# A change to a kernel

A Trainium2 kernel in raw Bass. Each change is traced through the code before it is run; then its result is given, and at the end why.

## The inputs

From the reference program:

~~~python
kernel_name = 'mk_gnn_preln_d2_gnn_r8_91cdb6'
~~~

The reference program's inputs, by name, type and shape:

~~~text
x: float32 [6250, 128]
src: int32 [206250]
dst: int32 [206250]
edge_attr_50: float32 [206250, 50]
edge_type_3: int32 [206250]
node_type_3: int32 [6250]
L0_gnn_emb_table: float32 [3, 128]
L0_gnn_W: float32 [3, 128, 128]
L0_gnn_att_src: float32 [3, 128]
L0_gnn_att_dst: float32 [3, 128]
L0_gnn_bias: float32 [3, 128]
L1_gnn_fW1: float32 [50, 128]
L1_gnn_fb1: float32 [128]
L1_gnn_fW2: float32 [128, 128]
L1_gnn_fb2: float32 [128]
L1_gnn_dW: float32 [128, 128]
L1_gnn_db: float32 [128]
L1_gnn_uW1: float32 [128, 128]
L1_gnn_ub1: float32 [128]
L1_gnn_uW2: float32 [128, 128]
L1_gnn_ub2: float32 [128]
~~~

## The kernel

This version passes the check below. Parts that the changes do not touch are left out, as marked.

~~~python
import numpy as np
import concourse.bass as bass
from concourse import mybir
from contextlib import ExitStack
N, D, NT, RBF = 6250, 128, 3, 50
E = 206250
P = 128
CH = 6
UE = CH * P
SL = 6
NU = -(-E // (UE * SL)) * SL
TURNS = NU // SL
UNITS = -(-E // UE)
REST = UNITS - (TURNS - 1) * SL
REST_CH = -(-(E - (UNITS - 1) * UE) // P)
# ... lines 16 to 18 left out
G = 7
TILES = -(-N // P)
GROUPS = TILES // G
GN = G * P
NP = TILES * P
NW = NP + W
# ... lines 25 to 32 left out
HALVES = ((0, 4), (4, G))
assert TILES % G == 0 and TQ <= P and GN // 2 <= 512
# ... lines 35 to 40 left out
class Held:
    def __init__(self, nc, ctx):
        sb = lambda name, shape, dt=fp32: ctx.enter_context(nc.sbuf_tensor(name, shape, dt))
# ... lines 44 to 60 left out
        self.first_x = self.plan[:, :, :].rearrange("p u c -> p (u c)")[:, 0:GN].rearrange("p (t f) -> p t f", t=G)
# ... lines 62 to 73 left out
def prepare(nc, h, a, acc, state, typ, table, project, sources):
    with ExitStack() as ctx:
        sb = lambda name, shape, dt=fp32: ctx.enter_context(nc.sbuf_tensor("pr_" + name, shape, dt))
        pb = lambda name, n=1024: ctx.enter_context(nc.psum_tensor("pr_" + name, [P, n], fp32))
        sem = lambda name: ctx.enter_context(nc.semaphore("pr_" + name))
# ... lines 79 to 86 left out
        nt_i = sb("nt_i", [PIECES, 2, GN], i32)
        nt1h = [sb(f"nt1h{s}", [PIECES, GN], bf16) for s in range(2)]
# ... lines 89 to 92 left out
        x_in, nt_in, out_done = ([sem(f"{k}{s}") for s in range(n)] for k, n in (("x_in", 3), ("nt_in", 2), ("out_done", 2)))
# ... lines 94 to 98 left out
        def part(k):
            a0, a1 = HALVES[k]
            return a0 * P, a1 * P
        def pieces(g):
            return enumerate(HALVES if g == GROUPS - 1 else ((0, G),), g + 1)
        @block.sync
        def _(sp):
            def types(g):
                sp.dma_start(nt_i[:, g % 2, :], a["node_type_3"][0:1, g * GN:(g + 1) * GN].to_broadcast([PIECES, GN])).then_inc(nt_in[g % 2], 16)
            def load_x(g):
                sp.dma_start(x[:, g, :, :], a["x"][g, :, :, :]).then_inc(x_in[g % 3], 16)
            def store(g):
                for n, (a0, a1) in pieces(g):
                    sp.wait_ge(s_feat, n)
                    sp.wait_ge(s_as, n)
                    sp.dma_start(table[g * GN + a0 * P:g * GN + a1 * P, :].rearrange("(t p) r -> p t r", p=P),
                                 rows[:, g % SLOTS, a0:a1, :]).then_inc(out_done[g > 0], 16)
# ... lines 116 to 149 left out
            sp.wait_ge(out_done[0], 16)
            sp.wait_ge(out_done[1], 16 * GROUPS)
        @block.gpsimd
        def _(pool):
# ... lines 154 to 161 left out
            for k, pad in enumerate((state[0:64, :, NP:NW], acc[:, :, NP:NW])):
# ... lines 163 to 178 left out
        def _(pe):
# ... lines 180 to 188 left out
            def turn(g):
                for n, (a0, a1) in pieces(g):
# ... lines 191 to 193 left out
                    for t in range(a0, a1):
                        last = nc.tensor.transpose(ps_x[:, t * P:(t + 1) * P], rows[:, g % SLOTS, t, 0:D], h.ident)
                    last.then_inc(s_turn, 1)
            def score_rows(g, k):
# ... lines 198 to 201 left out
                nc.tensor.matmul(ps_l[0:64, n0:n1], rows_w[:, :], acc[:, 0, g * GN + n0:g * GN + n1], start=True, stop=True).then_inc(s_row, 1)
            def back(g):
                if g:
                    pe.wait_ge(s_as, g)
                for k in range(2):
# ... lines 207 to 209 left out
                    for t in range(*HALVES[k]):
                        last = nc.tensor.transpose(ps_s[:, 8 * t:8 * t + 2 * NT], state[0:2 * NT, 0, g * GN + t * P:g * GN + (t + 1) * P],
# ... lines 212 to 238 left out
        def _(act):
            def targets(g):
                for k in range(2):
                    n0, n1 = part(k)
                    act.wait_ge(s_row, 2 * g + k + 1)
                    nc.scalar.copy(state[0:64, 0, g * GN + n0:g * GN + n1], ps_l[0:64, n0:n1]).then_inc(s_target, 1)
            def sources_of(g):
                for n, (a0, a1) in pieces(g):
                    act.wait_ge(s_back, n)
                    nc.scalar.copy(rows[:, g % SLOTS, a0:a1, D + 1:ROW],
                                   ps_s[:, 8 * a0:8 * a1].rearrange("p (t k) -> p t k", k=8)[:, :, NT:2 * NT]).then_inc(s_as, 1)
# ... lines 250 to 254 left out
            def normal(g):
                act.wait_ge(s_shift, g + 1)
                if g >= SLOTS:
                    act.wait_ge(out_done[0], 16)
# ... lines 259 to 276 left out
        def _(dve):
            def normalised(g):
                dve.wait_ge(s_relu, g + 1)
                dve.wait_ge(s_emb, g + 1)
                for n, (a0, a1) in pieces(g):
                    own = rows[:, g % SLOTS, a0:a1, 0:D]
                    nc.vector.tensor_tensor(own, own, ps_e[:, a0 * P:a1 * P].rearrange("p (t f) -> p t f", t=a1 - a0), ALU.add).then_inc(s_feat, 1)
            def turned(g):
                for n, (a0, a1) in pieces(g):
                    dve.wait_ge(s_turn, n)
                    nc.vector.tensor_copy(acc[:, 0, g * GN + a0 * P:g * GN + a1 * P], ps_x[:, a0 * P:a1 * P]).then_inc(s_xt, 1)
# ... lines 288 to 303 left out
            def split_embeddings():
# ... lines 305 to 315 left out
                for k in range(2):
                    dve.wait_ge(s_pieces, 5 + k)
                    nc.vector.scalar_tensor_tensor(out=piece[2][:, :], in0=piece[k][:, :], scalar=h.third[0:PIECES, k:k + 1], in1=piece[2][:, :],
                                                   op0=ALU.mult, op1=ALU.add).then_inc(s_pieces, 1)
            def weights():
# ... lines 321 to 324 left out
                nc.vector.tensor_tensor(rows_w[:, 32:32 + NT], rows_w[:, 0:NT], rows_w[:, NT:2 * NT], ALU.add).then_inc(s_score, 1)
# ... lines 326 to 334 left out
            def windows():
# ... lines 336 to 341 left out
                nc.vector.tensor_scalar(h.narrow[:, :], h.wide[:, :], -1.0, 1.0, ALU.mult, ALU.add)
                nc.vector.tensor_scalar(h.passes[:, :], h.wide[:, :], PASSES - 1.0, 1.0, ALU.mult, ALU.add).then_inc(s_steps, 1)
# ... lines 344 to 363 left out
def start_pass(nc, dve, h, r, steps, key_ready, begun, bank, typ=None, less_key=None):
# ... lines 365 to 370 left out
    link(nc.vector.tensor_scalar(base, h.ubase[:, :], h.narrow[:, :], h.sweep[:, :], ALU.mult, ALU.add))
    nc.vector.tensor_copy(h.base_i[:, :], base)
    link(nc.vector.tensor_tensor(rel, h.dst[:, :, :], base.unsqueeze(2).to_broadcast([P, NU, CH]), ALU.subtract))
    link(nc.vector.scalar_tensor_tensor(out=h.sweep[:, :], in0=h.wide[:, :], scalar=float(W), in1=h.sweep[:, :], op0=ALU.mult, op1=ALU.add))
    link(nc.vector.tensor_scalar(h.key[:, :, :], rel, -0.5, None, ALU.is_gt))
    link(nc.vector.scalar_tensor_tensor(out=h.key[:, :, :], in0=rel, scalar=W - 0.5, in1=h.key[:, :, :], op0=ALU.is_lt, op1=ALU.mult))
    if typ is not None:
        link(nc.vector.scalar_tensor_tensor(out=rel, in0=typ[:, :, :], scalar=float(W), in1=rel, op0=ALU.mult, op1=ALU.add))
    link(nc.vector.scalar_tensor_tensor(out=rel, in0=rel, scalar=1.0, in1=h.key[:, :, :], op0=ALU.add, op1=ALU.mult))
    if typ is None:
# ... lines 381 to 383 left out
    if less_key is not None:
        nc.vector.tensor_scalar(less_key, rel, -1.0, -STEP, ALU.add, ALU.mult).then_inc(key_ready, 1)
    else:
        nc.vector.tensor_scalar(h.key[:, :, :], rel, -1.0, None, ALU.add).then_inc(key_ready, 1)
    dve.wait_ge(key_ready, r + 1)
    dve.sem_inc(begun, 1)
def bases(nc, engine, h, first, count):
    return nc.values_load_multi_w_load_instructions(h.base_i[0:1, bass.ds(first, count)], engines=[engine],
                                                    min_val=0, max_val=N,
                                                    skip_runtime_bounds_check_because="a destination is a node, a padding edge's is N")[1]
def turns(eng, body):
    body(0, True, SL)
    with eng.Fori(1, TURNS - 1) as i:
# ... lines 397 to 403 left out
def slot(unit):
    return unit % SL
# ... lines 406 to 414 left out
def carry_turns(eng, body):
    body(0, True, SL, 0)
    with eng.Fori(1, SPAN) as i:
        body(i, False, SL, 0)
    with eng.Fori(1, CARRIED) as t, eng.Fori(0, SPAN) as j:
        body(SPAN * t + j, False, SL, t, j)
    with eng.Fori(SPAN * CARRIED, TURNS - 1) as i:
# ... lines 422 to 428 left out
class Carry:
# ... lines 430 to 440 left out
    def collect(self, nc, sp, table, b, q):
        todo = range(q * P // (SPAN * LOADS), (q + 1) * P // (SPAN * LOADS))
        for first in range(todo[0], todo[-1] + 1, 8):
            part = range(first, min(first + 8, todo[-1] + 1))
            rows = nc.values_load_multi_w_load_instructions(
                self.lists[:, b, part[0]:part[-1] + 1], engines=[mybir.EngineType.SP], min_val=0, max_val=N - 1,
                skip_runtime_bounds_check_because="a source is a node")[1]
            for p, row in zip(part, rows):
                sp.dma_start(self.stage[p:p + 1, b, :], table[bass.ds(row, 1), :]).then_inc(self.rows_in, 16)
def load_indices(nc, sp, a, h, idx, idx_in, gathered, landed, carry, table, xg, xg_free, ahead=lambda r, i, v: None):
# ... lines 451 to 458 left out
    def deliver(r, t, b):
        sp.wait_ge(carry.rows_in, 16 * P * (r * CARRIED + t))
        sp.sem_inc(carry.turn, 1)
        sp.wait_ge(xg_free, r * UNITS + SPAN * t * SL + CARRY_SLOT + 1)
# ... lines 463 to 478 left out
    with sp.Fori(0, passes) as r:
# ... lines 480 to 482 left out
        with sp.Fori(0, CARRIED // 2 - 1) as p:
# ... lines 484 to 498 left out
def gather_units(pool, passes, table, xg, width, idx, idx_in, gathered, xg_free, pool_turn, carry):
    with pool.Fori(0, passes) as r:
        def turn(i, first, count, carried=None):
            for s in range(count):
                if s % LOAD == 0:
                    pool.wait_ge(idx_in[s // LOAD], 16 * (r * TURNS + i + 1))
                pool.wait_ge(xg_free, r * UNITS + (XS if first else i * SL + s + 1))
                pool.sem_inc(pool_turn, 1)
                taken = carried is not None and s == CARRY_SLOT
# ... lines 508 to 511 left out
        with pool.Fori(1, SPAN) as i:
            turn(i, False, SL)
        with pool.Fori(1, SPANS - 1) as t:
            turn(SPAN * t, False, SL, t)
            with pool.Fori(1, SPAN) as j:
                turn(SPAN * t + j, False, SL)
        turn(SPAN * CARRIED, False, SL, CARRIED)
        with pool.Fori(SPAN * CARRIED + 1, TURNS - 1) as i:
# ... lines 520 to 523 left out
def attention_edges(nc, h, a, acc, state, typ, table, project, sources):
    with ExitStack() as ctx:
        sb = lambda name, shape, dt=fp32: ctx.enter_context(nc.sbuf_tensor("ae_" + name, shape, dt))
        pb = lambda name, n=512: ctx.enter_context(nc.psum_tensor("ae_" + name, [P, n], fp32))
        sem = lambda name: ctx.enter_context(nc.semaphore("ae_" + name))
# ... lines 529 to 542 left out
        ps_y = project.ring[:, 0:1024]
# ... lines 544 to 546 left out
        scores = ps_y[:, :].rearrange("p (h k) -> p h k", h=2)[:, :, 0:HALF]
# ... lines 548 to 578 left out
        def _(act):
            nc.scalar.copy(acc[:, 1:NT, 0:NP], acc[:, 0, 0:NP].unsqueeze(1).to_broadcast([P, NT - 1, NP]))
            with act.Fori(0, pass_count(act, h)) as r:
# ... lines 582 to 586 left out
                def copy_sums(n, fresh):
                    if not fresh:
# ... lines 589 to 594 left out
                def raw(n, s, fresh):
                    if not fresh:
# ... lines 597 to 607 left out
                def turn(i, first, count):
                    for s in range(count):
                        n = r * UNITS + i * SL + s + 1
# ... lines 611 to 623 left out
                n = (r + 1) * UNITS
                last, before = slot(UNITS - 1), slot(UNITS - 2)
# ... lines 626 to 637 left out
        def _(pe):
# ... lines 639 to 641 left out
            with pe.Fori(0, pass_count(pe, h)) as r:
                def sums(n, s, chunks, fresh, count=CH):
                    if 0 in chunks:
                        pe.wait_ge(s_e, n)
                        if not fresh:
                            pe.wait_ge(s_by_key, n - 1)
                    for c in chunks:
                        last = nc.tensor.matmul(ps_k[0:KEYS, 0:D + 1], by_chunk[s % 3][:, c, :], xg[:, s % XS, c, 0:D + 1], start=(c == 0), stop=(c == count - 1))
                    if count - 1 in chunks:
                        last.then_inc(s_sum, 1)
                def back(n, fresh):
                    pe.wait_ge(s_by_key, n)
                    if not fresh:
# ... lines 655 to 660 left out
                def targets(n, base, fresh):
                    if not fresh:
# ... lines 663 to 672 left out
                def turn(i, first, count):
                    base = bases(nc, mybir.EngineType.PE, h, i * SL, count)
                    for s in range(count):
                        n = r * UNITS + i * SL + s + 1
# ... lines 677 to 679 left out
                        if lag3:
                            sums(n - 3, s - 3, range(0, CH // 2), first and s == 3)
# ... lines 682 to 684 left out
                        if lag3:
                            sums(n - 3, s - 3, range(CH // 2, CH), False)
# ... lines 687 to 692 left out
                n = (r + 1) * UNITS
                last, before = slot(UNITS - 1), slot(UNITS - 2)
                highest_row(n - 1)
                sums(n - 2, slot(UNITS - 3), range(CH), False)
# ... lines 697 to 700 left out
                sums(n - 1, before, range(CH), False)
                maxima(n, last)
                back(n - 1, False)
                sums(n, last, range(REST_CH), False, REST_CH)
# ... lines 705 to 711 left out
        def _(dve):
# ... lines 713 to 716 left out
            with dve.Fori(0, pass_count(dve, h)) as r:
# ... lines 718 to 721 left out
                def score(n, s, i, carried, j):
# ... lines 723 to 727 left out
                    nc.vector.tensor_reduce(out=sc[:, s % 2, :], in_=pick[:, :, :], op=ALU.add, axis=AX.X).then_inc(s_score, 1)
                def mask(n, s):
                    dve.wait_ge(s_raw, n)
                    nc.vector.scalar_tensor_tensor(out=scores, in0=off[:, s % 2, :, :].rearrange("p (h c) k -> p h (c k)", h=2), scalar=-1.0,
                                                   in1=scores, op0=ALU.mult, op1=ALU.add).then_inc(s_masked, 1)
                def leaky(n, s):
                    dve.wait_ge(s_upper, n)
                    nc.vector.scalar_tensor_tensor(out=by_half[s % 3], in0=scores, scalar=SLOPE, in1=upper[:, :].rearrange("p (h k) -> p h k", h=2),
                                                   op0=ALU.mult, op1=ALU.add).then_inc(s_leaky, 1)
# ... lines 737 to 751 left out
                def subtract(n, s):
                    dve.wait_ge(s_less, n)
                    nc.vector.tensor_tensor(by_chunk[s % 3], by_chunk[s % 3], less_max[s % 2].unsqueeze(1).to_broadcast([P, CH, KEYS]),
                                            ALU.add).then_inc(s_sub, 1)
                def scale(n, s, base, fresh, final):
                    win = bass.ds(base, W)
                    dve.wait_ge(s_rescale, n)
                    if not fresh:
# ... lines 760 to 764 left out
                def add_sums(n, base, final):
# ... lines 766 to 769 left out
                    nc.vector.tensor_tensor(acc[:, :, win], acc[:, :, win], kv(ps_a[:, 0:KEYS]), ALU.add)
                    nc.vector.tensor_tensor(state[64:65, :, win], state[64:65, :, win], kv(ps_a[64:65, KEYS:2 * KEYS]), ALU.add).then_inc(s_den, 1)
                def step(n, s, i, unit, base, stages, fresh, carried=None, j=0, late=0):
# ... lines 773 to 784 left out
                    if rescaled:
                        scale(n - 3, s - 3, base(3), fresh and s == 3, late > 1)
# ... lines 787 to 792 left out
                def turn(i, first, count, carried, j=0):
                    back = 0 if first else 4
                    base = bases(nc, mybir.EngineType.DVE, h, i * SL - back, count - 2 + back)
                    for s in range(count):
                        step(r * UNITS + i * SL + s + 1, s, i, i * SL + s, lambda k: base[s + back - k],
# ... lines 798 to 801 left out
                base = bases(nc, mybir.EngineType.DVE, h, UNITS - 4, 4)
                for q in range(4):
                    step((r + 1) * UNITS + q + 1, slot(UNITS) + q, None, None, lambda k: base[q + 4 - k], range(q + 1, 5), False, late=q + 1)
                dve.wait_ge(s_den, (r + 1) * UNITS)
            dve.sem_inc(merged, 1)
            dve.wait_ge(project.loaded, 48)
            for t in range(1, NT):
                nc.vector.tensor_tensor(project.bias[:, 0, :], project.bias[:, 0, :], project.bias[:, t, :], ALU.add).then_inc(project.summed, 1)
                dve.wait_ge(project.summed, t)
PAIRS = ((0, 1), (2, 3), (4, 5), (6,))
class Project:
    def __init__(self, nc, ctx):
        sb = lambda name, shape: ctx.enter_context(nc.sbuf_tensor("pj_" + name, shape, fp32))
# ... lines 815 to 820 left out
        self.loaded, self.summed, self.first_in, self.firsts, self.pairs, self.moved, self.spread, self.raised = (
            ctx.enter_context(nc.semaphore("pj_" + k)) for k in "loaded summed first_in firsts pairs moved spread raised".split())
# ... lines 823 to 837 left out
    def first(self, nc, acc, g, half):
        for k in range(*HALVES[half]):
# ... lines 840 to 852 left out
def part_counts():
    order = [(k, 0) for k in range(G)]
    order += [(g * G + k, t) for g in range(GROUPS) for run in RUNS for t in range(1, NT) for k in run]
    return {part: n + 1 for n, part in enumerate(order)}
def finish_attention(nc, h, a, acc, table, y, project, sources):
    with ExitStack() as ctx:
        sb = lambda name, shape, dt=fp32: ctx.enter_context(nc.sbuf_tensor("fa_" + name, shape, dt))
        pb = lambda name: ctx.enter_context(nc.psum_tensor("fa_" + name, [P, 1024], fp32))
        sem = lambda name: ctx.enter_context(nc.semaphore("fa_" + name))
# ... lines 862 to 866 left out
        ht = sb("ht", [P, GN])
        ps_h, ps_m = pb("ps_h"), pb("ps_m")
        ps_den = ps_m[:, 0:NT * TILES].rearrange("p (t j) -> p t j", t=NT)
        x_in, stored = ([sem(f"{k}{s}") for s in range(n)] for k, n in (("x_in", GROUPS), ("stored", 2)))
        (s_den, s_inverted, db_in, epsilon, s_bias, s_xb, s_scaled, s_part, s_stats, s_var,
         s_dev, s_inv, s_shift, s_relu, s_late, s_y, s_turned, s_ht, s_hd, s_hdc) = (sem(k) for k in (
# ... lines 873 to 878 left out
        def _(sp):
            def load_x(g):
                sp.dma_start(rows(g), a["x"][g, :, :, :]).then_inc(x_in[g], 16)
            def store(g, a0=0, a1=G, late=0):
                sp.wait_ge(s_hdc, g + 1 + late)
                sp.dma_start(table[g * GN + a0 * P:g * GN + a1 * P, :].rearrange("(t p) r -> p t r", p=P), hd[:, g % 2, a0:a1, :]).then_inc(stored[g % 2], 16)
# ... lines 885 to 892 left out
            for n, k in enumerate((1, 0)):
                store(GROUPS - 1, *HALVES[k], n)
# ... lines 895 to 897 left out
        def _(pool):
            def add_bias(g):
# ... lines 900 to 903 left out
                for a0, a1 in HALVES:
                    nc.gpsimd.tensor_tensor(rows(g)[:, a0:a1, :], rows(g)[:, a0:a1, :],
                                            project.bias[:, 0, :].unsqueeze(1).to_broadcast([P, a1 - a0, D]),
                                            ALU.add).then_inc(s_bias if g else s_xb, 1)
            def add_scaled(g):
                for k, (a0, a1) in enumerate(HALVES):
                    pool.wait_ge(s_bias, 2 * g - 1 + k)
                    pool.wait_ge(s_scaled, 2 * g - 1 + k)
                    nc.gpsimd.tensor_tensor(rows(g)[:, a0:a1, :], rows(g)[:, a0:a1, :], scaled[:, g % 2, a0:a1, :], ALU.add).then_inc(s_xb, 1)
            def add_relu(g):
                pool.wait_ge(s_relu, 2 * g + 2)
                nc.gpsimd.tensor_tensor(y[:, g, :, :], rows(g), relu[:, g % 2, :, :], ALU.add).then_inc(s_y, 1)
# ... lines 916 to 927 left out
        def _(pe):
            def first(g, k):
                if g == 1:
                    pe.wait_ge(s_part, max(parts[j, 0] for j in range(*HALVES[k])))
# ... lines 932 to 938 left out
            def turn(g, k):
                a0, a1 = HALVES[k]
# ... lines 941 to 946 left out
                for j in range(a0, a1):
                    last = nc.tensor.transpose(ps_h[:, j * P:(j + 1) * P], relu[:, g % 2, j, :], h.ident)
                last.then_inc(s_turned, 1)
            def messages(g, halves=(0, 1)):
                for n, k in enumerate(halves):
# ... lines 952 to 956 left out
                    for j in range(*HALVES[k]):
# ... lines 958 to 986 left out
        def _(act):
            def scale_first(g, k):
# ... lines 989 to 992 left out
                for j in range(*HALVES[k]):
# ... lines 994 to 998 left out
            for g in range(GROUPS):
# ... lines 1000 to 1006 left out
                if g > 1:
                    act.wait_ge(s_y, g - 1)
                order = (0, 1) if g < GROUPS - 1 else (1, 0)
                for a0, a1 in HALVES[:2 if g < GROUPS - 1 else 1]:
                    for j in range(a0, a1):
                        last = nc.scalar.activation(relu[:, g % 2, j, :], rows(g)[:, j, :], ACT.Relu, bias=shift[:, j:j + 1], scale=inv[:, j:j + 1])
                    last.then_inc(s_relu, 1)
                for n, k in enumerate(order):
                    a0, a1 = HALVES[k]
# ... lines 1016 to 1018 left out
                    nc.scalar.copy(ht[:, a0 * P:a1 * P], ps_h[:, a0 * P:a1 * P]).then_inc(s_ht, 1)
        @block.vector
        def _(dve):
            def combine(g, run, kinds=range(1, NT)):
                for t in kinds:
                    for k in run:
                        j = g * G + k
                        half = 1 if k < HALVES[0][1] else 2
# ... lines 1027 to 1034 left out
                        nc.vector.scalar_tensor_tensor(out=rows(g)[:, k, :], in0=project.part(j, t), scalar=r[:, t, j:j + 1], in1=rows(g)[:, k, :],
                                                       op0=ALU.mult, op1=ALU.add).then_inc(s_part, 1)
            def store_messages(g):
# ... lines 1038 to 1040 left out
                nc.vector.tensor_tensor(hd[:, g % 2, :, :], ps_m[:, 0:GN].rearrange("p (t f) -> p t f", t=G),
                                        db[:, :].unsqueeze(1).to_broadcast([P, G, D]), ALU.add).then_inc(s_hdc, 1)
            def late_rows(g):
                a0, a1 = HALVES[1]
                dve.wait_ge(s_y, g - 1)
                dve.wait_ge(s_shift, g + 1)
                for j in range(a0, a1):
                    last = nc.vector.tensor_scalar(relu[:, g % 2, j, :], rows(g)[:, j, :], inv[:, j:j + 1], shift[:, j:j + 1], ALU.mult, ALU.add)
                last.then_inc(s_late, 1)
                dve.wait_ge(s_late, 1)
                nc.vector.tensor_scalar(relu[:, g % 2, a0:a1, :], relu[:, g % 2, a0:a1, :], 0.0, None, ALU.max).then_inc(s_late, 1)
            def late_messages(g):
                dve.wait_ge(stored[g % 2], 16 * (g // 2))
                for n, k in enumerate((1, 0)):
                    a0, a1 = HALVES[k]
                    dve.wait_ge(s_hd, 2 * g + n + 1)
                    nc.vector.tensor_tensor(hd[:, g % 2, a0:a1, :], ps_m[:, a0 * P:a1 * P].rearrange("p (t f) -> p t f", t=a1 - a0),
                                            db[:, :].unsqueeze(1).to_broadcast([P, a1 - a0, D]), ALU.add).then_inc(s_hdc, 1)
            def group(g):
                for run in RUNS:
                    for k in run:
                        dve.wait_ge(s_part, parts[g * G + k, NT - 1])
                        last = nc.vector.bn_stats(stats[:, k, :], rows(g)[:, k, :])
                last.then_inc(s_stats, 1)
                dve.wait_ge(s_stats, g + 1)
                for j in range(G):
                    last = nc.vector.bn_aggr(moments[:, j, :], stats[:, j, :])
                last.then_inc(s_var, 1)
                if g == 0:
                    nc.vector.reciprocal(r[:, :, 2 * G:TILES], ps_den[:, :, 2 * G:TILES]).then_inc(s_inverted, 1)
                    dve.wait_ge(db_in, 16)
                    dve.wait_ge(s_inverted, 2)
                if g + 1 < GROUPS:
                    combine(g + 1, RUNS[0])
                dve.wait_ge(s_dev, g + 1)
                nc.vector.reciprocal(inv[:, :], dev[:, :]).then_inc(s_inv, 1)
                dve.wait_ge(s_inv, g + 1)
                nc.vector.scalar_tensor_tensor(out=shift[:, :], in0=moments[:, :, 0], scalar=-1.0, in1=inv[:, :],
                                               op0=ALU.mult, op1=ALU.mult).then_inc(s_shift, 1)
                if g == GROUPS - 1:
                    late_rows(g)
                if g:
                    store_messages(g - 1)
                if g + 1 < GROUPS:
                    for run in RUNS[1:]:
                        combine(g + 1, run)
            nc.vector.memset(eps[:, :], EPS).then_inc(epsilon, 1)
            dve.wait_ge(s_den, 1)
            nc.vector.reciprocal(r[:, :, 0:2 * G], ps_den[:, :, 0:2 * G]).then_inc(s_inverted, 1)
            dve.wait_ge(s_inverted, 1)
            combine(0, range(G), (0,))
            for run in RUNS:
                combine(0, run)
            for g in range(GROUPS):
                group(g)
            g = GROUPS - 1
            late_messages(g)
            dve.wait_ge(s_relu, 2 * g + 1)
            dve.wait_ge(s_late, 2)
            nc.vector.tensor_tensor(y[:, g, :, :], rows(g), relu[:, g % 2, :, :], ALU.add)
def convolution_edges(nc, h, a, acc, update, table, sources, project, y, out):
    with ExitStack() as ctx:
        sb = lambda name, shape, dt=fp32: ctx.enter_context(nc.sbuf_tensor("ce_" + name, shape, dt))
        pb = lambda name, n=1024: ctx.enter_context(nc.psum_tensor("ce_" + name, [P, n], fp32))
        sem = lambda name: ctx.enter_context(nc.semaphore("ce_" + name))
        H = UE // 2
        fw1, fb1, fw2, fb2 = sb("fw1", [RBF, D]), sb("fb1", [D, 1]), sb("fw2", [D, D]), sb("fb2", [P, D])
        xg = sb("xg", [P, XS, CH, D])
        ea = sb("ea", [RBF, LOADS, LOAD * UE])
        hid = sb("hid", [P, 2, UE])
        msg = sb("msg", [P, 3, CH, D])
        hot = sb("hot", [P, 3, CH, W])
        ps_h, ring = pb("ps_h"), pb("ring", 3072)
        ps_a = [ring[:, 512 * b:512 * b + 512] for b in range(2)]
        ps_f = [ring[:, 2048:3072], ring[:, 1024:2048]]
        ps_u, ps_y = [ps_h, ring[:, 2048:3072]], [ring[:, 0:1024], ring[:, 1024:2048]]
        up_hid = sb("up_hid", [P, 2, GN])
        half = GN // 2
        sem_landed = sem("landed")
        gathered = [sem(f"gathered{s}") for s in range(XS)]
        ea_in = [sem(f"ea_in{v}") for v in range(LOADS)]
        carry = Carry(sb, lambda name: sem("c_" + name), D, project)
        (w_in, pool_turn, steps, key_ready, begun, cleared, s_hid, s_act, s_flt, s_bias, s_msg, s_sum, s_acc) = (
            sem("c_" + k) for k in "w_in pool_turn steps key_ready begun cleared hid act flt bias msg sum acc".split())
        merged, out_done, s_u, s_up_hid, s_v, s_up_bias, s_y = (sem("f_" + k) for k in "merged out_done u hid v bias y".split())
        block = ctx.enter_context(nc.Block())
        @block.sync
        def _(sp):
            sp.dma_start(fw1[:, :], a["L1_gnn_fW1"][:, :]).then_inc(w_in, 16)
            sp.dma_start(fb1[:, :], a["L1_gnn_fb1"].rearrange("(f o) -> f o", o=1)).then_inc(w_in, 16)
            sp.dma_start(fw2[:, :], a["L1_gnn_fW2"][:, :]).then_inc(w_in, 16)
            sp.dma_start(fb2[:, :], a["L1_gnn_fb2"].rearrange("(o f) -> o f", o=1).to_broadcast([P, D])).then_inc(w_in, 16)
            update.load(sp, a)
            def attributes(r, i, v):
                sp.wait_ge(s_hid, r * UNITS + (XS if isinstance(i, int) and i == 0 else (i - 1) * SL + LOAD * (v + 1) + XS))
# ... lines 1136 to 1146 stand in the diff
            with act.Fori(0, pass_count(act, h)) as r:
                def turn(i, first, count):
                    for s in range(count):
                        n, b = r * UNITS + i * SL + s + 1, s % 2
                        act.wait_ge(s_hid, n + XS)
                        if not (first and s < 2):
                            act.wait_ge(s_flt, n - 2)
                        nc.scalar.activation(hid[:, b, :].rearrange("p (k e) -> p k e", k=2), ps_h[:, :].rearrange("p (k e) -> p k e", k=2)[:, :, 0:H],
                                             ACT.Silu, bias=fb1[:, :]).then_inc(s_act, 1)
                turns(act, turn)
            def hidden(g, s, fresh):
                act.wait_ge(s_u, g + 1)
                if not fresh:
                    act.wait_ge(s_v, g - 1)
                nc.scalar.activation(up_hid[:, s, :].rearrange("p (k n) -> p k n", k=2), ps_u[s][:, :].rearrange("p (k n) -> p k n", k=2)[:, :, 0:half],
                                     ACT.Silu, bias=update.b1[:, :]).then_inc(s_up_hid, 1)
            act.wait_ge(update.loaded, 64)
            hidden(0, 0, True)
            hidden(1, 1, True)
            with act.Fori(0, (GROUPS - 3) // 2) as i:
                hidden(2 * i + 2, 0, False)
                hidden(2 * i + 3, 1, False)
            hidden(GROUPS - 1, 0, False)
        @block.gpsimd
        def _(pool):
            gather_units(pool, project.pool_passes, table, xg, D, sources.idx, sources.idx_in, gathered, s_msg, pool_turn, carry)
        @block.tensor
        def _(pe):
            pe.sem_inc(s_hid, XS)
            pe.wait_ge(w_in, 64)
            with pe.Fori(0, pass_count(pe, h)) as r:
                def filters(n, s, fresh):
                    b = s % 2
                    pe.wait_ge(s_act, n)
                    if not fresh:
                        pe.wait_ge(s_msg, n - 2 + XS)
                    elif b:
                        pe.wait_ge(key_ready, r + 1)
                    for c in range(CH):
                        last = nc.tensor.matmul(ps_f[b][:, c * D:(c + 1) * D], hid[:, b, c * P:(c + 1) * P], fw2[:, :], start=True, stop=True)
                    last.then_inc(s_flt, 1)
                def sums(n, s, fresh, count=CH):
                    if not fresh:
                        pe.wait_ge(s_acc, n - 2)
                    pe.wait_ge(s_msg, n + XS)
                    for c in range(count):
                        last = nc.tensor.matmul(ps_a[s % 2][:, 0:W], msg[:, s % 3, c, :], hot[:, s % 3, c, :], start=(c == 0), stop=(c == count - 1))
                    last.then_inc(s_sum, 1)
                def turn(i, first, count):
                    for s in range(count):
                        n = r * UNITS + i * SL + s + 1
                        if not (first and s < 1):
                            pe.wait_ge(s_act, n - 1)
                        if s % LOAD == 0:
                            pe.wait_ge(ea_in[s // LOAD], 16 * (r * TURNS + i + 1))
                        for k in range(2):
                            q = (2 * (s % LOAD) + k) * H
                            last = nc.tensor.matmul(ps_h[:, k * 512:k * 512 + H], fw1[:, :], ea[:, s // LOAD, q:q + H], start=True, stop=True)
                        last.then_inc(s_hid, 1)
                        if not (first and s < 1):
                            filters(n - 1, (s - 1) % SL, first and s < 3)
                        if not (first and s < 3):
                            sums(n - 3, (s - 3) % SL, first and s < 5)
# ... lines 1210 to 1221 stand in the diff
                                            acc[:, bass.ds(g * GN + k * half, half)], start=True, stop=True)
                last.then_inc(s_u, 1)
            def second_product(g, s, fresh):
                pe.wait_ge(s_up_hid, g + 1)
                if not fresh:
# ... lines 1227 to 1232 stand in the diff
            first_product(0, 0)
            for g in range(2):
                first_product(g + 1, 1 - g)
                second_product(g, g, True)
            with pe.Fori(0, (GROUPS - 3) // 2) as i:
# ... lines 1238 to 1244 stand in the diff
            nc.vector.memset(h.sweep[:, :], 0.0).then_inc(cleared, 1)
            nc.vector.memset(acc[:, :], 0.0).then_inc(cleared, 1)
            dve.wait_ge(cleared, 2)
            dve.wait_ge(w_in, 64)
            with dve.Fori(0, pass_count(dve, h)) as r:
                def one_hot(unit, s):
                    keys = h.key[:, bass.ds(unit, 1), :].rearrange("p o c -> p (o c)")
                    nc.vector.tensor_tensor(hot[:, s % 3, :, :], h.iota[:, 0:W].unsqueeze(1).to_broadcast([P, CH, W]),
                                            keys.unsqueeze(2).to_broadcast([P, CH, W]), ALU.is_equal)
                def messages(n, s, i, carried, j=0):
                    filt = ps_f[s % 2][:, 0:CH * D].rearrange("p (c f) -> p c f", c=CH)
                    dve.wait_ge(s_flt, n)
                    nc.vector.tensor_tensor(filt, filt, fb2[:, :].unsqueeze(1).to_broadcast([P, CH, D]), ALU.add).then_inc(s_bias, 1)
                    dve.wait_ge(s_bias, n)
                    carry.landed(dve, r, s, carried)
                    dve.wait_ge(gathered[s], landed_by(r, i, s, carried, j))
                    nc.vector.tensor_tensor(msg[:, s % 3, :, :], filt, xg[:, s % XS, :, :], ALU.mult).then_inc(s_msg, 1)
                def merge(n, s, base, fresh):
                    dve.wait_ge(s_sum, n)
                    if not fresh:
                        dve.wait_ge(s_acc, n - 1)
                    win = bass.ds(base, W)
                    nc.vector.tensor_tensor(acc[:, win], acc[:, win], ps_a[s % 2][:, 0:W], ALU.add).then_inc(s_acc, 1)
                def turn(i, first, count, carried, j=0):
                    back = 0 if first else 4
                    base = bases(nc, mybir.EngineType.DVE, h, i * SL - back, count - 4 + back)
                    for s in range(count):
                        n, v = r * UNITS + i * SL + s + 1, (s - 1) % SL
                        if not (first and s < 4):
                            merge(n - 4, (s - 4) % SL, base[s + back - 4], first and s == 4)
                        if not (first and s < 1):
                            one_hot(i * SL + s - 1, v)
                            messages(n - 1, v, i if s else i - 1, carried, j)
                start_pass(nc, dve, h, r, steps, key_ready, begun, ring)
                carry_turns(dve, turn)
                n = (r + 1) * UNITS
                base = bases(nc, mybir.EngineType.DVE, h, UNITS - 4, 4)
                merge(n - 3, slot(UNITS - 4), base[0], False)
                one_hot(UNITS - 1, slot(UNITS - 1))
                messages(n, slot(UNITS - 1), TURNS - 1, CARRIED)
                for k in range(1, 4):
                    merge(n - 3 + k, slot(UNITS - 4 + k), base[k], False)
                dve.wait_ge(s_acc, n)
            dve.sem_inc(merged, 1)
            dve.wait_ge(update.loaded, 64)
            def add_bias(g):
                of = y[:, bass.ds(g, 1), :, :].rearrange("p o t f -> p (o t) f")
                nc.vector.tensor_tensor(of, of, update.b2[:, :].unsqueeze(1).to_broadcast([P, G, D]), ALU.add).then_inc(s_up_bias, 1)
            def add_update(g, s):
                dve.wait_ge(s_v, g + 1)
                dve.wait_ge(s_up_bias, g + 1)
                of = y[:, bass.ds(g, 1), :, :].rearrange("p o t f -> p (o t f)")
                nc.vector.tensor_tensor(of, of, ps_y[s][:, 0:GN], ALU.add).then_inc(s_y, 1)
            add_bias(0)
            with dve.Fori(0, (GROUPS - 1) // 2) as i:
# ... lines 1300 to 1306 stand in the diff
        self.w1, self.b1, self.w2, self.b2 = sb("w1", [D, D]), sb("b1", [D, 1]), sb("w2", [D, D]), sb("b2", [P, D])
        self.loaded = ctx.enter_context(nc.semaphore("up_loaded"))
    def load(self, sp, a):
        sp.dma_start(self.w1[:, :], a["L1_gnn_uW1"][:, :]).then_inc(self.loaded, 16)
        sp.dma_start(self.b1[:, :], a["L1_gnn_ub1"].rearrange("(f o) -> f o", o=1)).then_inc(self.loaded, 16)
        sp.dma_start(self.w2[:, :], a["L1_gnn_uW2"][:, :]).then_inc(self.loaded, 16)
        sp.dma_start(self.b2[:, :], a["L1_gnn_ub2"].rearrange("(o f) -> o f", o=1).to_broadcast([P, D])).then_inc(self.loaded, 16)
def program(nc, a, out):
    table0 = nc.dram_tensor("table0", (NP, ROW), fp32).ap()
    table1 = nc.dram_tensor("table1", (NP, D), fp32).ap()
    with ExitStack() as ctx:
        h = Held(nc, ctx)
        sums = ctx.enter_context(nc.sbuf_tensor("sums", [P, NT, NW], fp32))
        project, attention_sources, sources = Project(nc, ctx), Sources(nc, ctx, "ae"), Sources(nc, ctx, "ce")
        with ExitStack() as banks:
            with nc.sbuf_tensor("state", [P, NT, NW], fp32) as state, nc.sbuf_tensor("typ", [P, NU, CH], bf16) as typ:
                prepare(nc, h, a, sums, state, typ, table0, project, attention_sources)
                project.ring = banks.enter_context(nc.psum_tensor("ring", [P, 2048], fp32))
                attention_edges(nc, h, a, sums, state, typ, table0, project, attention_sources)
            y = ctx.enter_context(nc.sbuf_tensor("y", [P, GROUPS, G, D], fp32))
            finish_attention(nc, h, a, sums, table1, y, project, sources)
        update = Update(nc, ctx)
        messages = sums[:, 0, :]
        convolution_edges(nc, h, a, messages, update, table1, sources, project, y, out)
def kernel(**inputs):
    import concourse.bacc as bacc
    from concourse.bass_utils import run_bass_kernel_spmd
    def padded(v, n, fill):
        return np.concatenate([v, np.full((n - v.shape[0],) + v.shape[1:], fill, v.dtype)])
    def by_unit(v, fill):
        return padded(np.asarray(v), EP, fill).reshape(NU, CH, P).transpose(0, 2, 1)
    given = {k: np.asarray(v) for k, v in inputs.items()}
    arrays = {k: given[k] for k in (
        "L0_gnn_W", "L0_gnn_bias", "L1_gnn_fW1", "L1_gnn_fb1", "L1_gnn_fW2", "L1_gnn_fb2",
        "L1_gnn_dW", "L1_gnn_db", "L1_gnn_uW1", "L1_gnn_ub1", "L1_gnn_uW2", "L1_gnn_ub2")}
    arrays["cst"], arrays["ones"] = constants(), np.ones((16, NT * NW // 16), np.float32)
    arrays["x"] = padded(given["x"], NP, 0).reshape(GROUPS, G, P, D).transpose(0, 2, 1, 3)
    arrays["node_type_3"] = padded(given["node_type_3"], NP, 0).reshape(1, NP)
    src = by_unit(given["src"], 0).reshape(NU // LOAD, LOAD, P, CH).transpose(0, 2, 1, 3)
    arrays["src"] = np.pad(src.reshape(NU // LOAD, 2, P // 2, LOAD * CH), ((0, 0), (0, 0), (0, 1), (0, 0)))
    carried = (SPAN * SL * np.arange(1, SPANS) + CARRY_SLOT) * CH + CH - 1
    arrays["src_rows"] = padded(given["src"], EP, 0).reshape(NU * CH, P)[np.append(carried, carried[0])]
    arrays["dst"] = by_unit(given["dst"], N).transpose(1, 0, 2)
    arrays["dst_by_unit"] = padded(given["dst"], EP, N).reshape(NU, UE)
    arrays["edge_type_3"] = by_unit(given["edge_type_3"], 0).transpose(1, 0, 2)
    attr = padded(given["edge_attr_50"], EP, 0).T.reshape(RBF // 10, 10, EP)
    arrays["edge_attr_50"] = np.pad(attr, ((0, 0), (0, 1), (0, 0)))
    arrays["emb"] = np.tile(given["L0_gnn_emb_table"], (3, 1))
    arrays["w_t"] = given["L0_gnn_W"].transpose(2, 0, 1)
    arrays["att"] = np.stack([given["L0_gnn_att_dst"], given["L0_gnn_att_src"]], 1).reshape(2 * NT, D).T
    nc = bacc.Bacc("TRN2", target_bir_lowering=False, num_devices=1)
    arrays = {"in_" + k: np.ascontiguousarray(v) for k, v in arrays.items()}
    a = {k[3:]: nc.dram_tensor(k, v.shape, mybir.dt.from_np(v.dtype), kind="ExternalInput").ap() for k, v in arrays.items()}
    out = nc.dram_tensor("out_x", (NP, D), fp32, kind="ExternalOutput").ap()
    program(nc, a, out)
    r = run_bass_kernel_spmd(nc, [arrays], core_ids=[0])
    return r.results[0]["out_x"][:N]
~~~

## The check

Each version is built for the chip and then run in the instruction-level simulator with its race detector on. The run must end, and the outputs must be finite and agree with the reference within bounds. A version can fail by a data race, a semaphore race, a deadlock, NaN or inf, wrong values, a read of memory that it has not written, or a refusal by the build. The simulator fills memory that was never written with NaN and refuses most reads of bytes that still belong to an earlier tile.

## Change 1, to the kernel above

~~~diff
--- before.py
+++ after.py
@@ -1136,11 +1136,15 @@
                 sp.dma_start(ea[:, v, :],
                              a["edge_attr_50"][:, 0:10, bass.ds((i * LOADS + v) * LOAD * UE, LOAD * UE)]).then_inc(ea_in[v], 16)
             load_indices(nc, sp, a, h, sources.idx, sources.idx_in, gathered, sem_landed, carry, table, xg, s_msg, attributes)
-            with sp.Fori(0, GROUPS) as g:
+            with sp.Fori(0, GROUPS - 1) as g:
                 sp.wait_ge(s_y, g + 1)
                 sp.dma_start(out[bass.ds(g * GN, GN), :].rearrange("(t p) f -> p t f", p=P),
                              y[:, bass.ds(g, 1), :, :].rearrange("p o t f -> p (o t) f")).then_inc(out_done, 16)
-            sp.wait_ge(out_done, 16 * GROUPS)
+            for k, (a0, a1) in enumerate(HALVES):
+                sp.wait_ge(s_y, GROUPS + k)
+                sp.dma_start(out[(GROUPS - 1) * GN + a0 * P:(GROUPS - 1) * GN + a1 * P, :].rearrange("(t p) f -> p t f", p=P),
+                             y[:, GROUPS - 1, a0:a1, :]).then_inc(out_done, 16)
+            sp.wait_ge(out_done, 16 * (GROUPS + 1))
         @block.scalar
         def _(act):
             act.wait_ge(w_in, 64)
@@ -1210,12 +1214,16 @@
                 turns(pe, turn)
                 n = (r + 1) * UNITS
                 filters(n, slot(UNITS - 1), False)
-                for k in (2, 1):
-                    sums(n - k, slot(UNITS - 1 - k), False)
+                def unused(columns):
+                    nc.tensor.matmul(ps_h[:, 0:columns], fw2[:, :], hid[:, slot(UNITS - 1) % 2, 0:columns], start=True, stop=True)
+                sums(n - 2, slot(UNITS - 3), False)
                 for k in range(2):
-                    nc.tensor.matmul(ps_h[:, k * 512:(k + 1) * 512], fw2[:, :], hid[:, slot(UNITS - 1) % 2, 0:512], start=True, stop=True)
+                    unused(512)
+                sums(n - 1, slot(UNITS - 2), False)
+                for k in range(3):
+                    unused(512)
                 sums(n, slot(UNITS - 1), False, REST_CH)
-                nc.tensor.matmul(ps_h[:, 0:512], fw2[:, :], hid[:, slot(UNITS - 1) % 2, 0:512], start=True, stop=True)
+                unused(256)
             def first_product(g, s):
                 for k in range(2):
                     last = nc.tensor.matmul(ps_u[s][:, k * 512:k * 512 + half], update.w1[:, :],
@@ -1227,6 +1235,8 @@
                     pe.wait_ge(s_y, g - 1)
                 for j in range(G):
                     last = nc.tensor.matmul(ps_y[s][:, j * P:(j + 1) * P], up_hid[:, s, j * P:(j + 1) * P], update.w2[:, :], start=True, stop=True)
+                    if fresh is None and j == HALVES[0][1] - 1:
+                        last.then_inc(s_v, 1)
                 last.then_inc(s_v, 1)
             pe.wait_ge(update.loaded, 64)
             pe.wait_ge(merged, 1)
@@ -1238,7 +1248,7 @@
                 for s in range(2):
                     first_product(2 * i + s + 3, 1 - s)
                     second_product(2 * i + s + 2, s, False)
-            second_product(GROUPS - 1, 0, False)
+            second_product(GROUPS - 1, 0, None)
         @block.vector
         def _(dve):
             dve.sem_inc(s_msg, XS)
@@ -1300,7 +1310,10 @@
                 for s in range(2):
                     add_bias(2 * i + s + 1)
                     add_update(2 * i + s, s)
-            add_update(GROUPS - 1, 0)
+            for k, (a0, a1) in enumerate(HALVES):
+                dve.wait_ge(s_v, GROUPS + k)
+                nc.vector.tensor_tensor(y[:, GROUPS - 1, a0:a1, :], y[:, GROUPS - 1, a0:a1, :],
+                                        ps_y[0][:, a0 * P:a1 * P].rearrange("p (t f) -> p t f", t=a1 - a0), ALU.add).then_inc(s_y, 1)
 class Update:
     def __init__(self, nc, ctx):
         sb = lambda name, shape: ctx.enter_context(nc.sbuf_tensor("up_" + name, shape, fp32))
~~~

### Trace

1. Hunks in order.
 - Output stores (sync): six looped stores plus two half stores of group 6; touches `s_y`, `out_done`, `y`, `out`.
 - End of each PE pass: filler matmuls renamed `unused`, moved and resized; touches `ps_h`, `fw2`, `hid`.
 - `second_product`: an extra `s_v` increment when `fresh is None`, after j = 3.
 - Last call passes `None` in place of `False`.
 - DVE end: `add_update(GROUPS - 1, 0)` becomes two inline half adds over `y[:, 6]` and `ps_y[0]`, each behind a wait on `s_v`.

2. Constants. TILES = 49, GROUPS = 7, GN = 896, HALVES = (0,4),(4,7). E = 206250, UE = 768, so UNITS = 269, TURNS = 45, REST = 5. 268 * 768 = 205824 leaves 426 edges, so REST_CH = 4. Slots: `slot(268)` = 4, `slot(267)` = 3, `slot(266)` = 2.

3. Stores. The loop runs g = 0..5 and waits for `s_y` 1..6. Then k = 0 waits for 7 and k = 1 for 8. On DVE, `add_update` of groups 0..5 gives six increments and the two halves give 7 and 8. `out_done` receives 6 + 2 = 8 DMAs of 16, total 128, and the last wait is `16 * (GROUPS + 1)` = 128. Only the full total is waited for, so the order in which DMAs land does not matter. DRAM rows: 6 * 896 = 5376 to 5888, then 5888 to 6272; 6272 = NP, in bounds and disjoint. `y[:, 6, a0:a1, :]` is [128, 4, 128] and then [128, 3, 128], matching the rearranged destinations. Counts and shapes close here.

4. Fillers: can they overwrite `ps_h` while ScalarE still reads it? `filters(n, ...)` begins with `pe.wait_ge(s_act, n)`, and the activation that reads `ps_h` for unit n carries that increment. It also completes the write of `hid[:, 0]`, since slot 4 % 2 = 0. All fillers come after it in PE order. Columns 0:512 fill one bank exactly; 256 fits within it. Operands are `fw2` [128,128] and `hid[:, 0, 0:512]` or `0:256`, all SBUF and all loaded.

5. Fillers against the next user. In the next pass ScalarE rewrites `hid[:, 0]` only after `act.wait_ge(s_hid, n + XS)`, which a PE matmul issued after the fillers increments. The Trainium skill states that matmuls start and complete in program order, so the fillers' reads are done. After the last pass, `first_product(0, 0)` writes `ps_h` from the same engine. This closes.

6. Order of `sums`. Old k = 2, 1 used slots 2 and 3; the new calls `sums(n - 2, slot(UNITS - 3))` and `sums(n - 1, slot(UNITS - 2))` use 2 and 3 as well. `sums(n - 1)` waits for `s_acc` n - 3, which DVE raises in `merge(n - 3, ...)` after `s_sum` n - 3, already produced by the last turn at s = 4. The fillers wait for nothing, so no cycle is added.

7. `second_product(6, 0, None)`. `not None` is true, so the printed `pe.wait_ge(s_y, g - 1)` still runs and waits for 5, which is `add_update(4, 0)`, the previous reader of `ps_y[0]`. The increment after j = 3 sits on matmul 3 and the final one on matmul 6, so no instruction carries both. `s_v` is 6 after group 5, then 7 and 8. DVE waits for `GROUPS + k` = 7 and 8. ScalarE's waits on `s_v` reach only g - 1 = 5. Counts agree.

8. Do DVE and PE meet in one PSUM bank? After `s_v` = 7 DVE reads `ps_y[0][:, 0:512]`, 2 KiB, while PE writes columns 512:896. `ps_h` takes 1024 fp32 columns and `ring` 3072, together exactly eight banks, so the boundary at column 512 is a bank boundary. j = 3 covers 384:512 and j = 4 starts at 512. No collision. The tensor_tensor has one PSUM input and one SBUF input, which is legal.

9. What did the removed `add_update` wait for? Its body has two waits: `dve.wait_ge(s_v, g + 1)` and `dve.wait_ge(s_up_bias, g + 1)`. For g = 6 the second is `s_up_bias` >= 7. The replacement has only `dve.wait_ge(s_v, GROUPS + k)`. Is the bias add of group 6 otherwise known to be finished?

10. DVE trips. `add_bias(0)`; i = 0: `add_bias(1)`, `add_update(0)`, `add_bias(2)`, `add_update(1)`; the middle trip i = 1 handles 3, 2, 4, 3; i = 2: `add_bias(5)`, `add_update(4)`, `add_bias(6)`, `add_update(5)`. Then comes the new half add on `y[:, 6, 0:4]`. `add_bias(6)` writes all of `y[:, 6]` and raises `s_up_bias` to 7. The highest wait left on that semaphore is in `add_update(5)`: `s_up_bias` >= 6, which proves only `add_bias(5)`.

11. Can the order come indirectly through `s_v` = 7? That increment is in `second_product(6)`, after `s_up_hid` 7 and `s_y` >= 5. `s_y` = 5 is raised by `add_update(4)`, which DVE issues before `add_bias(6)`. ScalarE's `hidden(6)` waits for `s_u` 7 and `s_v` 5; `s_v` 5 comes from PE's `second_product(4)`, behind `s_y` 3. No link reaches `s_up_bias` 7 or `s_y` 6. `s_v` = 8 is raised by the same product, so the second half has no link either.

12. Does queue order on VectorE suffice? The Trainium skill's VectorE page says the DRAIN does not make a same-engine read after write safe and that a semaphore is treated as needed. It also reports that one intervening DVE op removed the stale reads measured on hardware, and `add_update(5)` does stand between. That is a timing observation, not an ordering edge. In the surviving group loop, `add_bias(g + 1)` likewise stands between `add_bias(g)` and `add_update(g)`, and that code still takes the `s_up_bias` wait. Other same-engine chains wait too: `s_bias` in `messages`, `s_late` in `late_rows`. So the read and write of `y[:, 6]` after the bias write have no semaphore ordering them.

13. Weighing. Store counts, `s_v` counts, banks and fillers close. The one open item is the read-modify-write of `y[:, 6, 0:4]`, and then of 4:7, after `add_bias(6)` with the `s_up_bias` >= 7 wait gone. It is present on every schedule, since no other wait implies it. In-order execution would probably give right values, so the forecast is a report by the race detector on `y`, at the first half add. The remaining doubt is whether the detector counts the intervening vector op as ordering.

Verdict before the run: it fails with a data race (chance of passing: 14 in 100).

### Result

The version failed with a data race.

~~~text
RaceCondition: Single-core race (core 0)
READ(y) without proper synchronization with prior op WRITE(y) which is DVE instruction #5528, but this READ is only synchronized with DVE instructions through #5527.
Prior Instruction I-17576 : DVE TensorTensor out=[dt.float32@y_set:R[DVE_tmp_17583][[6272, 128], [1, 896]]] in=[dt.float32@y_set:R[DVE_tmp_17583][[6272, 128], [1, 896]], dt.float32@up_b2_set:[[128, 128], [0, 7], [1, 128]]] op=AluOpType.add  update:S[ce_f_bias]++1
Current Instruction I-17591 : DVE TensorTensor wait:S[ce_f_v]>=7 out=[dt.float32@y_set+5376:[[6272, 128], [1, 512]]] in=[dt.float32@y_set+5376:[[6272, 128], [1, 512]], dt.float32@ce_ring_set:[[3072, 128], [1, 512]]] op=AluOpType.add  update:S[ce_f_y]++1
~~~

## Trying a fix

Steps 9 to 11 found this fault: the message's READ of `y` at offset 5376, waiting only for `ce_f_v` >= 7, is the first half add, and the prior WRITE raising `ce_f_bias` is `add_bias(6)`. Restoring `s_up_bias` >= `GROUPS` before the loop orders both halves.

~~~diff
--- before.py
+++ after.py
@@ -1311,4 +1311,5 @@
                     add_bias(2 * i + s + 1)
                     add_update(2 * i + s, s)
+            dve.wait_ge(s_up_bias, GROUPS)
             for k, (a0, a1) in enumerate(HALVES):
                 dve.wait_ge(s_v, GROUPS + k)
~~~

`add_bias` runs for groups 0 to 6, so `s_up_bias` reaches 7 and the new wait can end; it stands on the engine that raised it, after the raising instruction, so no cycle arises. One wait covers both halves, which write disjoint parts of `y`. What remains is a fault that this race hid, perhaps in the two stores or the moved fillers, whose counts and banks close in the trace. Chance of passing: 90 in 100.

The patched version passed the check.

The pass confirms that the missing wait was the only fault the check reports; the patched version was not run on a chip. The patch cures the fault with the order that the removed call had, and keeps the split stores, half adds and fillers. It gives up no overlap that was safe: both halves need the bias add of group 6. The moved fillers were not tested alone.

## Why change 1 failed

The rule is the message's own: issue order on VectorE does not count as synchronisation with a prior write. Before the change, the `s_up_bias` wait inside `add_update` protected the read and write of `y[:, 6]`.

Harm on a chip is unclear (not run). The Trainium skill's VectorE page says the DRAIN does not make a same-engine read after write safe, yet reports that one intervening DVE op removed the stale reads it measured. Here `add_update(5)` intervenes.

The trace in hindsight. The forecast of the trace was right. Steps 9 to 11 decided it, and they hold. The result settles the doubt in step 13: the detector does not take the intervening `add_update(5)` as ordering. The reported pair is the one forecast, `y` at the first half add. The second half add, named beside it, is covered by the same repair wait. The closures of store counts, banks and fillers agree with the pass of the patched version, which keeps those edits.

To carry over. When a helper call is replaced by inline code that splits its work, list every wait in the helper's body. For each one left out, check whether the inline code still touches what that wait protected, and if it does, whether a remaining wait, directly or through another engine, proves the same earlier instruction finished; queue order on VectorE did not satisfy the checker here.
